# A change to a kernel

A Trainium2 kernel in raw Bass. Each change is traced through the code before it is run; then its result is given, and at the end why.

## The inputs

From the reference program:

~~~python
kernel_name = 'mk_cond_resid_d2_seqx_r4_ebd33e'
_drawn_inputs = setup_inputs
def setup_inputs(seed: int=0):
    np.random.seed(seed)
    _w = jnp.asarray
    def _rec_inputs():
        import jax
        import jax.numpy as jnp
        _rk = jax.random.key(seed)
        x = 7.22e-05 + 1 * jax.random.normal(jax.random.fold_in(_rk, 1), (8, 512, 256), jnp.float32)
        _lenS = 512 - jax.random.randint(jax.random.fold_in(_rk, 7), (8,), 0, max(1, 512 // 4) + 1, jnp.int32)
        _lenS2 = 512 - jax.random.randint(jax.random.fold_in(_rk, 8), (8,), 0, max(1, 512 // 4) + 1, jnp.int32)
        cond_8 = jax.random.uniform(jax.random.fold_in(_rk, 11), (8, 8), jnp.float32, 0.0, 0.999837)
        return (x, cond_8)
    x, cond_8 = _rec_inputs()
    def _L0_cond_setup():
        import jax, jax.numpy as jnp
        import numpy as np
        key = jax.random.key(seed)
        k1, k2, k3, k4, k5 = jax.random.split(key, 5)
        B, N, T, O, G = (32, 64, 256, 256, 8)
        x = jax.random.normal(k1, (B, N, T), dtype=jnp.float32)
        y = jax.random.uniform(k2, (B, G), dtype=jnp.float32)
        weight = jax.random.normal(k3, (G, O, T), dtype=jnp.float32) * (1.0 / np.sqrt(T))
        mask = jax.random.uniform(k4, (O, T), dtype=jnp.float32)
        bias = jax.random.normal(k5, (O,), dtype=jnp.float32)
        return {'x': x, 'y': y, 'weight': weight, 'mask': mask, 'bias': bias}
    _L0_cond_all = _L0_cond_setup()
    _L0_cond_in = {k: v for k, v in _L0_cond_all.items() if k in ('weight', 'mask', 'bias')}
    del _L0_cond_all
    def _L1_cond_setup():
        import jax, jax.numpy as jnp
        import numpy as np
        R = 16
        ALPHA = 32.0
        SCALING = ALPHA / R
        key = jax.random.key(seed)
        ks = jax.random.split(key, 6)
        B, T, C, O, E = (16, 375, 256, 256, 8)
        x = jax.random.normal(ks[0], (B, T, C), dtype=jnp.float32)
        w = jax.random.uniform(ks[1], (B, E), dtype=jnp.float32)
        W_base = jax.random.normal(ks[2], (O, C), dtype=jnp.float32) * 0.02
        b_base = jax.random.normal(ks[3], (O,), dtype=jnp.float32) * 0.02
        As = jax.random.normal(ks[4], (E, R, C), dtype=jnp.float32) * 0.02
        Bs = jax.random.normal(ks[5], (E, O, R), dtype=jnp.float32) * 0.02
        return {'x': x, 'w': w, 'W_base': W_base, 'b_base': b_base, 'As': As, 'Bs': Bs}
    _L1_cond_all = _L1_cond_setup()
    _L1_cond_in = {k: v for k, v in _L1_cond_all.items() if k in ('W_base', 'b_base', 'As', 'Bs')}
    del _L1_cond_all
    return {'x': x, 'cond_8': cond_8, 'L0_cond_weight': _L0_cond_in['weight'], 'L0_cond_mask': _L0_cond_in['mask'], 'L0_cond_bias': _L0_cond_in['bias'], 'L1_cond_W_base': _L1_cond_in['W_base'], 'L1_cond_b_base': _L1_cond_in['b_base'], 'L1_cond_As': _L1_cond_in['As'], 'L1_cond_Bs': _L1_cond_in['Bs']}
def setup_inputs(seed=0):
    import zlib
    import numpy as np
    out = dict(_drawn_inputs(seed))
    spreads = {}
    factors = {'L1_cond_b_base': 5.545}
    for name, (base, spread) in spreads.items():
        noise = np.random.default_rng([zlib.crc32(name.encode()), seed]).standard_normal(out[name].shape)
        drawn = base * np.exp(spread * noise) if base else spread * noise
        out[name] = jnp.asarray(drawn.astype(out[name].dtype))
    for name, factor in factors.items():
        out[name] = (out[name] * factor).astype(out[name].dtype)
    return out
~~~

## The kernel

This version passes the check below.

~~~python
import concourse.bass as bass
from concourse import mybir
from contextlib import ExitStack
def conditional_residual_kernel(nc: bass.Bass, head: bass.AP, rest: bass.AP, packs: bass.AP, factors_A: bass.AP,
                                factors_B: bass.AP,
                                base: bass.AP, rows: bass.AP, xT: bass.AP, outT: bass.AP):
    f32 = mybir.dt.float32
    f32r = mybir.dt.float32r
    bf16 = mybir.dt.bfloat16
    ALU = mybir.AluOpType
    ACT = mybir.ActivationFunctionType
    P = 128
    NB, _, XW = xT.shape
    NT = 2
    TOK = XW // NT
    C = base.shape[1] // NT
    H = P
    NG = 8
    TB = P // NG
    KQ = 2
    TQ = KQ * TB
    NQ = C // TQ
    MIXW = P
    EXPW = KQ * C
    PACKW = EXPW + NT * TQ
    SCALING = 32.0 / 16
    SINGLE = 4
    XBUF = 4
    W1BUF = 4
    WARM = 28
    assert packs.shape == (NQ - 1, P, PACKW)
    OB0, OB1, OA, OBT = NB, NB + NT, NB + 2 * NT, NB + 2 * NT + C
    cut = MIXW + C
    with ExitStack() as ctx:
        def sb(name, shape, dt=f32):
            return ctx.enter_context(nc.sbuf_tensor(name, shape, dt))
        def pb(name, shape):
            return ctx.enter_context(nc.psum_tensor(name, shape, f32))
        def sem(name):
            return ctx.enter_context(nc.semaphore(name))
        packs_sb = sb("packs_sb", [P, MIXW + NQ * PACKW])
        mix = packs_sb[:, 0:MIXW]
        def pack(q):
            at = MIXW + q * PACKW
            return (packs_sb[:, at:at + EXPW].rearrange("p (k c) -> p k c", k=KQ),
                    packs_sb[:, at + EXPW:at + PACKW].rearrange("p (j t) -> p j t", j=NT))
        lora_sb = sb("lora_sb", [P, OBT + C])
        cond_er = lora_sb[:, 0:NB]
        bias0 = lora_sb[:, OB0:OB0 + NT]
        bias1 = lora_sb[:, OB1:OB1 + NT]
        A_er = lora_sb[:, OA:OA + C]
        B_er = lora_sb[:, OBT:OBT + C]
        base_sb = sb("base_sb", [P, NT, C])
        rows_sb = sb("rows_sb", [P, NT + 1, C])
        base_rows = rows_sb[:, 0:NT, :]
        bias0_row = rows_sb[:, NT, :]
        x_sb = sb("x_sb", [P, NB, NT, TOK])
        warm = sb("warm", [P, 128], bf16)
        table_sb = sb("table_sb", [P, 1])
        ident = sb("ident", [P, P])
        row_products = sb("row_products", [P, C])
        A_bias0 = sb("A_bias0", [P, 1])
        bias_sum = sb("bias_sum", [P, NT])
        base_bias0 = sb("base_bias0", [P, NT])
        low_bias = sb("low_bias", [P, NB])
        bias_sb = sb("bias_sb", [P, NT, NB])
        A_hi = sb("A_hi", [P, C], f32r)
        A_lo = sb("A_lo", [P, C], f32r)
        B_hi = sb("B_hi", [P, NB, C], f32r)
        B_lo = sb("B_lo", [P, NB, C], f32r)
        W1 = sb("W1", [P, W1BUF, NT, C])
        W1_hi = sb("W1_hi", [P, W1BUF, NT, C], f32r)
        W1_lo = sb("W1_lo", [P, W1BUF, NT, C], f32r)
        W0 = sb("W0", [P, NB, NT, C])
        W0_hi = sb("W0_hi", [P, 2, NT, C], f32r)
        W0_lo = sb("W0_lo", [P, 2, NT, C], f32r)
        M_hi = sb("M_hi", [P, 2, NT, C], f32r)
        M_lo = sb("M_lo", [P, 2, NT, C], f32r)
        def diagonal(b):
            return W0[:, b].rearrange("p j (k c) -> p (j k) c", k=NT)[:, 0:2 * NT:NT + 1, :]
        x_hi = sb("x_hi", [P, XBUF, NT, TOK], f32r)
        x_lo = sb("x_lo", [P, XBUF, NT, TOK], f32r)
        out_sb = sb("out_sb", [P, 2, NT, TOK])
        ps_out = [pb(f"ps_out{i}", [P, TOK]) for i in range(2 * NT)]
        ps_merge = [pb(f"ps_merge{i}", [P, NT, C]) for i in range(2)]
        ps_lora = [pb(f"ps_lora{i}", [P, NT, C]) for i in range(2)]
        ps_mix = ps_out
        ps_first = ps_lora + ps_merge
        ps_last = ps_lora[0][:, 0, :]
        ps_bias = ps_out[3][:, 0:NT * NB].rearrange("p (j b) -> p j b", j=NT)
        ps_row = ps_out[3][:, C:2 * C]
        mix_in, lora_arrived, base_in, rows_in = sem("mix_in"), sem("lora_arrived"), sem("base_in"), sem("rows_in")
        B_arrived = sem("B_arrived")
        pack_in = [sem(f"pack_in{q}") for q in range(NQ)]
        x_in = [sem(f"x_in{b}") for b in range(NB)]
        warm_set, ident_zero, ident_done = sem("warm_set"), sem("ident_zero"), sem("ident_done")
        base_done, dots_done, low_done, fixed_done = sem("base_done"), sem("dots_done"), sem("low_done"), sem("fixed_done")
        row_done, bias_mm, bias_done, bhi_done, blo_done = sem("row_done"), sem("bias_mm"), sem("bias_done"), sem("bhi_done"), sem("blo_done")
        ahi_done, alo_done = sem("ahi_done"), sem("alo_done")
        lora_mm, w1_done, w1hi_done, w1lo_done = sem("lora_mm"), sem("w1_done"), sem("w1hi_done"), sem("w1lo_done")
        mix_mm, w0_done, w0hi_done, w0lo_done = sem("mix_mm"), sem("w0_done"), sem("w0hi_done"), sem("w0lo_done")
        ramp_hi, ramp_first, ramp_lo = sem("ramp_hi"), sem("ramp_first"), sem("ramp_lo")
        eye_first, eye_second, eye_done = sem("eye_first"), sem("eye_second"), sem("eye_done")
        merge_mm, mhi_done, mlo_done = sem("merge_mm"), sem("mhi_done"), sem("mlo_done")
        xhi_done, xlo_done = sem("xhi_done"), sem("xlo_done")
        apply_mm = sem("apply_mm")
        out_done = [sem(f"out_done{j}") for j in range(NT)]
        last_done = sem("last_done")
        stored = [[sem(f"stored{i}{j}") for j in range(NT)] for i in range(2)]
        block = ctx.enter_context(nc.Block())
        @block.sync
        def _(sp):
            sp.dma_start(lora_sb[:, 0:OBT], factors_A).then_inc(lora_arrived, 16)
            sp.dma_start(packs_sb[:, 0:cut], head).then_inc(mix_in, 16)
            sp.dma_start(packs_sb[:, cut:MIXW + PACKW], rest).then_inc(pack_in[0], 16)
            for q in range(1, NQ):
                at = MIXW + q * PACKW
                sp.dma_start(packs_sb[:, at:at + PACKW], packs[q - 1]).then_inc(pack_in[q], 16)
            for b in range(NB):
                sp.dma_start(x_sb[:, b], xT[b].rearrange("p (j n) -> p j n", j=NT)).then_inc(x_in[b], 16)
                if b == 0:
                    sp.dma_start(rows_sb[:, :, :], rows.rearrange("p (j c) -> p j c", j=NT + 1)).then_inc(rows_in, 16)
            for b in range(NB):
                for j in range(NT):
                    if b < NB - 1 or j < NT - 1:
                        sp.wait_ge(out_done[j], b + 1)
                        sp.dma_start(outT[b, j], out_sb[:, b % 2, j, :]).then_inc(stored[b % 2][j], 16)
            sp.wait_ge(last_done, 1)
            sp.dma_start(outT[NB - 1, 1, :, 0:TOK // 2],
                         out_sb[:, 1, 1, 0:TOK // 2]).then_inc(stored[1][1], 16)
            sp.wait_ge(out_done[1], NB)
            sp.dma_start(outT[NB - 1, 1, :, TOK // 2:TOK],
                         out_sb[:, 1, 1, TOK // 2:TOK]).then_inc(stored[1][1], 16)
            for i in range(2):
                for j in range(NT):
                    sp.wait_ge(stored[i][j], 16 * (NB // 2 + (i == 1 and j == 1)))
        @block.gpsimd
        def _(pool):
            pool.memset(ident[:, :], 0.0).then_inc(ident_zero, 1)
            pool.wait_ge(ident_zero, 1)
            pool.affine_select(out=ident[:, :], in_=ident[:, :], compare_op=ALU.not_equal, fill=1.0,
                               base=0, pattern=[[-1, P]], channel_multiplier=1).then_inc(ident_done, 1)
            pool.wait_ge(ident_done, 1)
            pool.wait_ge(base_in, 16)
            for j in range(NT):
                diag = base_sb[:, j, j * P:(j + 1) * P]
                pool.tensor_tensor(diag, diag, ident[:, :], ALU.add).then_inc(base_done, 1)
            def w1_lo(b):
                pool.wait_ge(w1hi_done, b + 1)
                if b >= W1BUF:
                    pool.wait_ge(merge_mm, b - W1BUF + 1)
                pool.tensor_tensor(W1_lo[:, b % W1BUF], W1[:, b % W1BUF], W1_hi[:, b % W1BUF].bitcast(f32),
                                   ALU.subtract).then_inc(w1lo_done, 1)
            def w0_lo(b):
                pool.wait_ge(w0hi_done, b - 1)
                pool.wait_ge(merge_mm, b - 1)
                pool.tensor_tensor(W0_lo[:, b % 2], W0[:, b], W0_hi[:, b % 2].bitcast(f32),
                                   ALU.subtract).then_inc(w0lo_done, 1)
            def eye(b):
                pool.tensor_tensor(diagonal(b), diagonal(b), ident[:, :].unsqueeze(1).to_broadcast([P, NT, P]),
                                   ALU.add).then_inc(eye_done, 1)
            w1_lo(0)
            w1_lo(1)
            w1_lo(2)
            pool.wait_ge(w0_done, NQ // 2)
            pool.tensor_tensor(W0[:, 0:2, 0, 0:H], W0[:, 0:2, 0, 0:H], ident[:, :].unsqueeze(1).to_broadcast([P, 2, P]),
                               ALU.add).then_inc(eye_first, 1)
            pool.wait_ge(ramp_hi, 1)
            pool.tensor_tensor(W0_lo[:, :, :, 0:H], W0[:, 0:2, :, 0:H], W0_hi[:, :, :, 0:H].bitcast(f32),
                               ALU.subtract).then_inc(ramp_first, 1)
            w1_lo(3)
            pool.wait_ge(w0_done, NQ)
            pool.wait_ge(xlo_done, 1)
            eye(2)
            eye(3)
            w0_lo(2)
            eye(4)
            w0_lo(3)
            for b in range(4, NB):
                if b + 1 < NB:
                    eye(b + 1)
                w0_lo(b)
                w1_lo(b)
        @block.scalar
        def _(act):
            def b_hi(b):
                nc.scalar.activation(B_hi[:, b], B_er, ACT.Copy,
                                     scale=cond_er[:, b:b + 1]).then_inc(bhi_done, 1)
            def w1_hi(b):
                act.wait_ge(w1_done, b + 1 if b < SINGLE else b // 2 * 2 + 2)
                if b >= W1BUF:
                    act.wait_ge(merge_mm, b - W1BUF + 1)
                nc.scalar.activation(W1_hi[:, b % W1BUF], W1[:, b % W1BUF], ACT.Copy).then_inc(w1hi_done, 1)
            def w0_hi(b):
                act.wait_ge(eye_done, b - 1)
                act.wait_ge(merge_mm, b - 1)
                nc.scalar.activation(W0_hi[:, b % 2], W0[:, b], ACT.Copy).then_inc(w0hi_done, 1)
            def m_hi(b):
                act.wait_ge(merge_mm, b + 1)
                if b >= 2:
                    act.wait_ge(apply_mm, 2 * (b - 1))
                nc.scalar.activation(M_hi[:, b % 2], ps_merge[b % 2][:, :, :], ACT.Copy).then_inc(mhi_done, 1)
            def split_x_hi(b):
                act.wait_ge(x_in[b], 16)
                if b >= XBUF:
                    act.wait_ge(apply_mm, 2 * (b - XBUF + 1))
                nc.scalar.activation(x_hi[:, b % XBUF], x_sb[:, b], ACT.Copy).then_inc(xhi_done, 1)
            def out0(b):
                act.wait_ge(apply_mm, 2 * b + 1)
                if b == 0:
                    act.wait_ge(bias_done, 1)
                if b >= 2:
                    act.wait_ge(stored[b % 2][0], 16 * (b // 2))
                nc.scalar.activation(out_sb[:, b % 2, 0, :], ps_out[b % 2 * NT][:, :], ACT.Identity,
                                     bias=bias_sb[:, 0, b:b + 1]).then_inc(out_done[0], 1)
            act.dma_start(lora_sb[:, OBT:OBT + C], factors_B).then_inc(B_arrived, 16)
            act.wait_ge(warm_set, 1)
            nc.scalar.activation(table_sb[:, :], warm[:, 0:1], ACT.Copy)
            act.dma_start(base_sb[:, :, :], base.rearrange("p (j o) -> p j o", j=NT)).then_inc(base_in, 16)
            act.wait_ge(B_arrived, 16)
            act.wait_ge(lora_arrived, 16)
            for b in range(NB):
                b_hi(b)
            w1_hi(0)
            w1_hi(1)
            w1_hi(2)
            act.wait_ge(eye_first, 1)
            nc.scalar.activation(W0_hi[:, 0:2, :, 0:H], W0[:, 0:2, :, 0:H], ACT.Copy).then_inc(ramp_hi, 1)
            w1_hi(3)
            split_x_hi(0)
            act.wait_ge(rows_in, 16)
            act.wait_ge(w0_done, NQ)
            nc.scalar.activation(ps_row, bias0_row, ACT.Copy).then_inc(row_done, 1)
            for b in range(2):
                act.wait_ge(eye_second, 1)
                nc.scalar.activation(W0_hi[:, b, :, H:C], W0[:, b, :, H:C], ACT.Copy).then_inc(ramp_hi, 1)
            m_hi(0)
            split_x_hi(1)
            w0_hi(2)
            m_hi(1)
            for b in range(NB):
                if b + 3 < NB:
                    w0_hi(b + 3)
                if b + 2 < NB:
                    split_x_hi(b + 2)
                if 4 <= b + 3 < NB:
                    w1_hi(b + 3)
                if b + 2 < NB:
                    m_hi(b + 2)
                out0(b)
            b = NB - 1
            act.wait_ge(apply_mm, 2 * b + 2)
            act.wait_ge(stored[b % 2][1], 16 * (b // 2))
            nc.scalar.activation(out_sb[:, b % 2, 1, 0:TOK // 2], ps_out[b % 2 * NT + 1][:, 0:TOK // 2], ACT.Identity,
                                 bias=bias_sb[:, 1, b:b + 1]).then_inc(last_done, 1)
        @block.vector
        def _(dve):
            nc.vector.memset(warm[:, :], 0.0).then_inc(warm_set, 1)
            def b_lo(b):
                dve.wait_ge(bhi_done, b + 1)
                nc.vector.scalar_tensor_tensor(out=B_lo[:, b], in0=B_er, scalar=cond_er[:, b:b + 1],
                                               in1=B_hi[:, b].bitcast(f32),
                                               op0=ALU.mult, op1=ALU.subtract).then_inc(blo_done, 1)
            def w1(b):
                dve.wait_ge(lora_mm, b + 1)
                nc.vector.tensor_tensor(W1[:, b], ps_first[b][:, :, :], base_sb[:, :, :],
                                        ALU.add).then_inc(w1_done, 1)
            def w1_pair(b):
                dve.wait_ge(lora_mm, SINGLE + (b - SINGLE) // 2 + 1)
                dve.wait_ge(w1lo_done, b - W1BUF + 2)
                at = b % W1BUF
                for j in range(NT):
                    nc.vector.tensor_tensor(W1[:, at:at + 2, j, :], ps_lora[j][:, :, :],
                                            base_sb[:, j, :].unsqueeze(1).to_broadcast([P, 2, C]),
                                            ALU.add).then_inc(w1_done, 1)
            def w0(q):
                dve.wait_ge(mix_mm, q + 1)
                dve.wait_ge(pack_in[q], 16)
                ts = slice(q * TQ, (q + 1) * TQ)
                nc.vector.tensor_tensor(
                    W0[:, :, :, ts].rearrange("p b j t -> p j b t"),
                    ps_mix[q % 4][:, :].rearrange("p (j b t) -> p j b t", j=NT, t=TQ),
                    pack(q)[1].unsqueeze(2).to_broadcast([P, NT, NB, TQ]),
                    ALU.mult).then_inc(w0_done, 1)
            def split_x_lo(b):
                dve.wait_ge(xhi_done, b + 1)
                if b >= XBUF:
                    dve.wait_ge(apply_mm, 2 * (b - XBUF + 1))
                nc.vector.tensor_tensor(x_lo[:, b % XBUF], x_sb[:, b], x_hi[:, b % XBUF].bitcast(f32),
                                        ALU.subtract).then_inc(xlo_done, 1)
            def m_lo(b):
                dve.wait_ge(mhi_done, b + 1)
                if b >= 2:
                    dve.wait_ge(apply_mm, 2 * (b - 1))
                nc.vector.tensor_tensor(M_lo[:, b % 2], ps_merge[b % 2][:, :, :], M_hi[:, b % 2].bitcast(f32),
                                        ALU.subtract).then_inc(mlo_done, 1)
            def out1(b):
                dve.wait_ge(apply_mm, 2 * b + 2)
                if b >= 2:
                    dve.wait_ge(stored[b % 2][1], 16 * (b // 2))
                nc.vector.tensor_scalar(out_sb[:, b % 2, 1, :], ps_out[b % 2 * NT + 1][:, :],
                                        bias_sb[:, 1, b:b + 1], None, ALU.add).then_inc(out_done[1], 1)
            def dot(row, out):
                return nc.vector.tensor_tensor_reduce(out=row_products[:, :], in0=row, in1=ps_row, scale=1.0,
                                                      scalar=0.0, op0=ALU.mult, op1=ALU.add, accum_out=out)
            def ramp_low(b):
                dve.wait_ge(ramp_hi, b + 2)
                nc.vector.tensor_tensor(W0_lo[:, b, :, H:C], W0[:, b, :, H:C], W0_hi[:, b, :, H:C].bitcast(f32),
                                        ALU.subtract).then_inc(ramp_lo, 1)
            dve.wait_ge(lora_arrived, 16)
            nc.vector.tensor_scalar(A_hi[:, :], A_er, SCALING, None, ALU.mult).then_inc(ahi_done, 1)
            dve.wait_ge(ahi_done, 1)
            nc.vector.scalar_tensor_tensor(out=A_lo[:, :], in0=A_er, scalar=SCALING, in1=A_hi[:, :].bitcast(f32),
                                           op0=ALU.mult, op1=ALU.subtract).then_inc(alo_done, 1)
            dve.wait_ge(B_arrived, 16)
            for b in range(4):
                b_lo(b)
            dve.wait_ge(base_done, NT)
            w1(0)
            b_lo(4)
            b_lo(5)
            w1(1)
            w0(0)
            w1(2)
            w0(1)
            w0(2)
            w0(3)
            w1(3)
            w0(4)
            w0(5)
            w0(6)
            w0(7)
            dve.wait_ge(w0_done, NQ)
            nc.vector.tensor_tensor(W0[:, 0:2, 1, H:C], W0[:, 0:2, 1, H:C], ident[:, :].unsqueeze(1).to_broadcast([P, 2, P]),
                                    ALU.add).then_inc(eye_second, 1)
            b_lo(6)
            ramp_low(0)
            ramp_low(1)
            split_x_lo(0)
            b_lo(7)
            m_lo(0)
            dve.wait_ge(row_done, 1)
            dve.wait_ge(rows_in, 16)
            dot(A_er, A_bias0[:, :]).then_inc(dots_done, 1)
            dve.wait_ge(dots_done, 1)
            nc.vector.tensor_scalar(low_bias[:, :], cond_er, A_bias0[:, :], SCALING,
                                    ALU.mult, ALU.mult).then_inc(low_done, 1)
            nc.vector.tensor_tensor(bias_sum[:, :], bias0, bias1, ALU.add).then_inc(fixed_done, 1)
            m_lo(1)
            split_x_lo(1)
            dve.wait_ge(bias_mm, 1)
            for j in range(NT):
                dve.wait_ge(dots_done, 1 + j)
                dot(base_rows[:, j, :], base_bias0[:, j:j + 1]).then_inc(dots_done, 1)
            dve.wait_ge(dots_done, 1 + NT)
            dve.wait_ge(fixed_done, 1)
            for j in range(NT):
                last = nc.vector.tensor_scalar(bias_sb[:, j, :], ps_bias[:, j, :], base_bias0[:, j:j + 1],
                                               bias_sum[:, j:j + 1], ALU.add, ALU.add)
            last.then_inc(bias_done, 1)
            dve.wait_ge(bias_done, 1)
            for b in range(1, NB):
                out1(b - 1)
                if b + 1 < NB:
                    split_x_lo(b + 1)
                    m_lo(b + 1)
                if b == 1 or b == 3:
                    w1_pair(b + 3)
            b = NB - 1
            dve.wait_ge(apply_mm, 2 * b + 3)
            dve.wait_ge(stored[b % 2][1], 16 * (b // 2))
            nc.vector.tensor_scalar(out_sb[:, b % 2, 1, TOK // 2:TOK], ps_last,
                                    bias_sb[:, 1, b:b + 1], None, ALU.add).then_inc(out_done[1], 1)
        @block.tensor
        def _(pe):
            def product(out, terms, lo_ready=None, mid_ready=None):
                for n, (hi_l, _, hi_r, _) in enumerate(terms):
                    nc.tensor.matmul(out, hi_l, hi_r, start=(n == 0), stop=False)
                if mid_ready is not None:
                    pe.wait_ge(*mid_ready)
                for hi_l, _, _, lo_r in terms:
                    nc.tensor.matmul(out, hi_l, lo_r, start=False, stop=False)
                if lo_ready is not None:
                    pe.wait_ge(*lo_ready)
                for n, (_, lo_l, hi_r, _) in enumerate(terms):
                    mm = nc.tensor.matmul(out, lo_l, hi_r, start=False, stop=(n == len(terms) - 1))
                return mm
            def lora_first():
                def term(b, j, left, right, first=False, last=False):
                    return nc.tensor.matmul(ps_lora[b][:, j, :], left[:, j * P:(j + 1) * P], right[:, b],
                                            start=first, stop=last)
                pe.wait_ge(ahi_done, 1)
                pe.wait_ge(bhi_done, 1)
                term(0, 0, A_hi, B_hi, first=True)
                pe.wait_ge(alo_done, 1)
                term(0, 0, A_lo, B_hi)
                pe.wait_ge(bhi_done, 2)
                term(1, 0, A_hi, B_hi, first=True)
                term(1, 0, A_lo, B_hi)
                pe.wait_ge(blo_done, 1)
                term(0, 0, A_hi, B_lo, last=True)
                term(0, 1, A_hi, B_hi, first=True)
                term(0, 1, A_lo, B_hi)
                term(0, 1, A_hi, B_lo, last=True).then_inc(lora_mm, 1)
                pe.wait_ge(blo_done, 2)
                term(1, 0, A_hi, B_lo, last=True)
                term(1, 1, A_hi, B_hi, first=True)
                term(1, 1, A_lo, B_hi)
                term(1, 1, A_hi, B_lo, last=True).then_inc(lora_mm, 1)
            def lora(b):
                pe.wait_ge(blo_done, b + 1)
                for j in range(NT):
                    cols = slice(j * P, (j + 1) * P)
                    mm = product(ps_first[b][:, j, :],
                                 [(A_hi[:, cols], A_lo[:, cols], B_hi[:, b], B_lo[:, b])])
                mm.then_inc(lora_mm, 1)
            def lora_pair(b):
                pe.wait_ge(blo_done, b + 2)
                pe.wait_ge(w1_done, b)
                both = slice(b, b + 2)
                for j in range(NT):
                    cols = slice(j * P, (j + 1) * P)
                    mm = product(ps_lora[j][:, :, :], [(A_hi[:, cols], A_lo[:, cols], B_hi[:, both], B_lo[:, both])])
                mm.then_inc(lora_mm, 1)
            def mixed(q):
                if q == 0:
                    pe.wait_ge(mix_in, 16)
                else:
                    pe.wait_ge(pack_in[q], 16)
                if q >= 4:
                    pe.wait_ge(w0_done, q - 3)
                dst = ps_mix[q % 4][:, :].rearrange("p (j b k t) -> p j b k t", j=NT, k=KQ, t=TB)
                for k in range(KQ):
                    if q == 0 and k == 1:
                        pe.wait_ge(pack_in[0], 16)
                    for j in range(NT):
                        mm = nc.tensor.matmul(dst[:, j, :, k, :], pack(q)[0][:, k, j * P:(j + 1) * P], mix,
                                              start=True, stop=True)
                mm.then_inc(mix_mm, 1)
            def merge_half(b, i, lo_ready):
                rows = slice(i * P, (i + 1) * P)
                return product(ps_merge[b % 2][:, i, :],
                               [(W0_hi[:, b % 2, j, rows], W0_lo[:, b % 2, j, rows],
                                 W1_hi[:, b % W1BUF, j], W1_lo[:, b % W1BUF, j]) for j in range(NT)], lo_ready)
            def merge(b):
                pe.wait_ge(w0hi_done, b - 1)
                pe.wait_ge(w1lo_done, b + 1)
                pe.wait_ge(mlo_done, b - 1)
                for i in range(NT):
                    mm = merge_half(b, i, (w0lo_done, b - 1))
                mm.then_inc(merge_mm, 1)
            def apply(b):
                pe.wait_ge(mhi_done, b + 1)
                pe.wait_ge(xhi_done, b + 1)
                m_lo_ready = (mlo_done, b + 1)
                for i in range(NT):
                    if b >= 2:
                        pe.wait_ge(out_done[i], b - 1)
                    if b == 1 and i == 1:
                        pe.wait_ge(bias_done, 1)
                    cols = slice(i * P, (i + 1) * P)
                    whole = b < NB - 1 or i < NT - 1
                    for n in [slice(0, TOK)] if whole else [slice(0, TOK // 2), slice(TOK // 2, TOK)]:
                        bank = ps_out[b % 2 * NT + i][:, n] if n.start == 0 else ps_last
                        product(bank, [(M_hi[:, b % 2, j, cols], M_lo[:, b % 2, j, cols],
                                        x_hi[:, b % XBUF, j, n], x_lo[:, b % XBUF, j, n]) for j in range(NT)],
                                m_lo_ready if i == 0 else None,
                                (xlo_done, b + 1) if i == 0 else None).then_inc(apply_mm, 1)
            pe.wait_ge(warm_set, 1)
            for _ in range(WARM):
                nc.tensor.matmul(ps_merge[0][:, 0, 0:P], warm[:, :], warm[:, :], start=True, stop=True)
            lora_first()
            lora(2)
            lora(3)
            for q in range(NQ):
                mixed(q)
            for b in range(2):
                pe.wait_ge(ramp_hi, 1)
                pe.wait_ge(w1lo_done, b + 1)
                pe.wait_ge(w1_done, b + 3)
                merge_half(b, 0, (ramp_first, 1))
            lora_pair(4)
            for b in range(2):
                pe.wait_ge(ramp_hi, 2 + b)
                merge_half(b, 1, (ramp_lo, 1 + b)).then_inc(merge_mm, 1)
            pe.wait_ge(w0_done, NQ)
            apply(0)
            pe.wait_ge(low_done, 1)
            for i in range(NT):
                mm = nc.tensor.matmul(ps_bias[:, i, :], B_er[:, i * P:(i + 1) * P], low_bias[:, :],
                                      start=True, stop=True)
            mm.then_inc(bias_mm, 1)
            for b in range(1, NB):
                if b + 1 < NB:
                    merge(b + 1)
                apply(b)
                if b == 2:
                    lora_pair(6)
def kernel(x, cond_8, L0_cond_weight, L0_cond_mask, L0_cond_bias,
           L1_cond_W_base, L1_cond_b_base, L1_cond_As, L1_cond_Bs):
    import numpy as np
    import concourse.bacc as bacc
    from concourse.bass_utils import run_bass_kernel_spmd
    P = 128
    x, cond, weight, mask, bias0, base, bias1, As, Bs = (
        np.asarray(a) for a in (x, cond_8, L0_cond_weight, L0_cond_mask, L0_cond_bias,
                                L1_cond_W_base, L1_cond_b_base, L1_cond_As, L1_cond_Bs))
    NB, TOK, C = x.shape
    G = weight.shape[0]
    NT = C // P
    TB = P // G
    R = As.shape[1]
    def halves(a):
        return np.ascontiguousarray(a.reshape(NT, P, -1).transpose(1, 0, 2).reshape(P, -1))
    KQ = 2
    TQ = KQ * TB
    NQ = C // TQ
    mix = np.zeros((G, TB, NB, TB), cond.dtype)
    for t in range(TB):
        mix[:, t, :, t] = cond.T
    experts = weight.reshape(G, C, NQ, KQ, TB).transpose(0, 4, 2, 3, 1).reshape(P, NQ, KQ * C)
    masks = mask.reshape(NT, P, NQ, TQ).transpose(1, 2, 0, 3).reshape(P, NQ, NT * TQ)
    packs = np.concatenate([mix.reshape(P, P), np.concatenate([experts, masks], axis=2).reshape(P, -1)], axis=1)
    A_er = As.reshape(G * R, C)
    lora = np.concatenate([np.repeat(cond.T, R, axis=0), halves(bias0[:, None]), halves(bias1[:, None]),
                           A_er, Bs.transpose(0, 2, 1).reshape(G * R, C)], axis=1)
    rows = np.concatenate([halves(base), np.broadcast_to(bias0, (P, C))], axis=1)
    xT = np.ascontiguousarray(x.transpose(0, 2, 1).reshape(NB, NT, P, TOK).transpose(0, 2, 1, 3).reshape(NB, P, NT * TOK))
    cut = P + C
    first = P + packs.shape[1] // NQ - P // NQ
    arrays = {"head": packs[:, :cut], "rest": packs[:, cut:first],
              "packs": packs[:, first:].reshape(P, NQ - 1, -1).transpose(1, 0, 2),
              "factors_A": lora[:, :-C], "factors_B": lora[:, -C:], "base": halves(base.T), "rows": rows, "xT": xT}
    arrays = {n: np.ascontiguousarray(a) for n, a in arrays.items()}
    nc = bacc.Bacc("TRN2", target_bir_lowering=False, num_devices=1)
    f32 = mybir.dt.float32
    args = [nc.dram_tensor(f"{n}_dram", a.shape, f32, kind="ExternalInput").ap() for n, a in arrays.items()]
    outT = nc.dram_tensor("outT_dram", (NB, NT, P, TOK), f32, kind="ExternalOutput").ap()
    conditional_residual_kernel(nc, *args, outT)
    r = run_bass_kernel_spmd(nc, [{f"{n}_dram": a for n, a in arrays.items()}], core_ids=[0])
    got = np.asarray(r.results[0]["outT_dram"])
    return np.ascontiguousarray(got.reshape(NB, C, TOK).transpose(0, 2, 1))
~~~

## The check

Each version is built for the chip and then run in the instruction-level simulator with its race detector on. The run must end, and the outputs must be finite and agree with the reference within bounds. A version can fail by a data race, a semaphore race, a deadlock, NaN or inf, wrong values, a read of memory that it has not written, or a refusal by the build. The simulator fills memory that was never written with NaN and refuses most reads of bytes that still belong to an earlier tile.

## Change 1, to the kernel above

~~~diff
--- before.py
+++ after.py
@@ -105,7 +105,7 @@
         xhi_done, xlo_done = sem("xhi_done"), sem("xlo_done")
         apply_mm = sem("apply_mm")
         out_done = [sem(f"out_done{j}") for j in range(NT)]
-        last_done = sem("last_done")
+        last_done, end_done = sem("last_done"), sem("end_done")
         stored = [[sem(f"stored{i}{j}") for j in range(NT)] for i in range(2)]
         block = ctx.enter_context(nc.Block())
         @block.sync
@@ -129,11 +129,11 @@
             sp.dma_start(outT[NB - 1, 1, :, 0:TOK // 2],
                          out_sb[:, 1, 1, 0:TOK // 2]).then_inc(stored[1][1], 16)
             sp.wait_ge(out_done[1], NB)
-            sp.dma_start(outT[NB - 1, 1, :, TOK // 2:TOK],
-                         out_sb[:, 1, 1, TOK // 2:TOK]).then_inc(stored[1][1], 16)
+            sp.dma_start(outT[NB - 1, 1, :, TOK // 2:TOK - P],
+                         out_sb[:, 1, 1, TOK // 2:TOK - P]).then_inc(stored[1][1], 16)
             for i in range(2):
                 for j in range(NT):
-                    sp.wait_ge(stored[i][j], 16 * (NB // 2 + (i == 1 and j == 1)))
+                    sp.wait_ge(stored[i][j], 16 * (NB // 2 + (2 if i == 1 and j == 1 else 0)))
         @block.gpsimd
         def _(pool):
             pool.memset(ident[:, :], 0.0).then_inc(ident_zero, 1)
@@ -253,6 +253,11 @@
             act.wait_ge(stored[b % 2][1], 16 * (b // 2))
             nc.scalar.activation(out_sb[:, b % 2, 1, 0:TOK // 2], ps_out[b % 2 * NT + 1][:, 0:TOK // 2], ACT.Identity,
                                  bias=bias_sb[:, 1, b:b + 1]).then_inc(last_done, 1)
+            act.wait_ge(apply_mm, 2 * b + 3)
+            nc.scalar.activation(out_sb[:, b % 2, 1, TOK - P:TOK], ps_last[:, P:2 * P], ACT.Identity,
+                                 bias=bias_sb[:, 1, b:b + 1]).then_inc(end_done, 1)
+            act.wait_ge(end_done, 1)
+            act.dma_start(outT[b, 1, :, TOK - P:TOK], out_sb[:, b % 2, 1, TOK - P:TOK]).then_inc(stored[1][1], 16)
         @block.vector
         def _(dve):
             nc.vector.memset(warm[:, :], 0.0).then_inc(warm_set, 1)
@@ -369,7 +374,7 @@
             b = NB - 1
             dve.wait_ge(apply_mm, 2 * b + 3)
             dve.wait_ge(stored[b % 2][1], 16 * (b // 2))
-            nc.vector.tensor_scalar(out_sb[:, b % 2, 1, TOK // 2:TOK], ps_last,
+            nc.vector.tensor_scalar(out_sb[:, b % 2, 1, TOK // 2:TOK - P], ps_last[:, 0:P],
                                     bias_sb[:, 1, b:b + 1], None, ALU.add).then_inc(out_done[1], 1)
         @block.tensor
         def _(pe):
~~~

### Trace

1. The diff, hunk by hunk.
 - Semaphores: `end_done` is added next to `last_done`.
 - sync: the second tail store shrinks from columns 256:512 to 256:384 of `outT[7, 1]`. The final wait on `stored[1][1]` goes from 16*(4+1)=80 to 16*(4+2)=96.
 - scalar: after the `last_done` activation come a wait on `apply_mm` 17, an activation from `ps_last[:, 128:256]` into `out_sb[:, 1, 1, 384:512]` that increments `end_done`, a wait on `end_done`, and a DMA issued from the scalar queue that adds 16 to `stored[1][1]`.
 - vector: the last `tensor_scalar` narrows to `ps_last[:, 0:128]` into `out_sb[:, 1, 1, 256:384]`.

2. Shapes. XW = 1024, NT = 2, TOK = 512, C = 256, P = 128, NB = 8. `ps_last = ps_lora[0][:, 0, :]` is [128, 256], so the slices 0:128 and 128:256 are in range and together cover it. They map to tokens 256:384 and 384:512. The DVE output is 128 columns from a 128-column input, and the ACT output is the same. The token ranges 0:256, 256:384 and 384:512 cover the row once. Coverage and values are right.

3. Operand legality. ACT may read fp32 PSUM and write SBUF. `bias_sb[:, 1, 7:8]` is the [P, 1] bias already used by the activation above it. The DMA is SBUF to DRAM on the scalar queue, which the kernel already uses for `factors_B` and `base`. Nothing here gives the build a reason to refuse.

4. Does `apply_mm` reach 17? Batches 0 to 6 give two increments each, which is 14. Batch 7 gives one for i = 0 (15), then i = 1 gives two: n = 0:256 makes 16 and n = 256:512 makes 17. ACT waits for 2*7+2 = 16, then 2*7+3 = 17. The seventeenth increment is attached to the final matmul of the `ps_last` product, and matmuls complete in program order. Both ACT and DVE therefore see finished sums, and the read-after-write closes.

5. Can the tail deadlock? PE needs `out_done[1]` >= 6 for batch 7, i = 1, which `out1(5)` supplies. It needs nothing from the new ACT instructions, which are the last on their queue. sync waits for `last_done`, then `out_done[1]` >= 8: `out1(0)` to `out1(6)` give 7 and the narrowed DVE instruction gives the eighth. No cycle is formed.

6. Count on `stored[1][1]`. Full stores for b = 1, 3, 5 give 48. The sync stores of 0:256 and 256:384 bring 80, and the ACT store brings 96. The last wait is 16*(4+2) = 96, the full total, so it cannot pass with any part outstanding even though two queues contribute. The other three `stored` semaphores get four stores each, 64 as awaited.

7. Can an early completion from the new DMA satisfy the `>= 48` wait on DVE falsely? The new DMA follows `act.wait_ge(stored[b % 2][1], 16 * (b // 2))` on ACT, so 48 has already been reached by the three older stores. The sync store of 0:256 follows `last_done`, behind that same wait. Only b = 1, 3, 5 can make up 48. The semaphore suspicion closes on that ACT wait.

8. SBUF hazards. ACT overwrites `out_sb[:, 1, 1, 384:512]`, last read by the b = 5 store. The ACT wait for 48 covers that. The DVE write to 256:384 is disjoint, and so is the earlier ACT write. The DMA read of 384:512 waits for `end_done`, carried by the producing activation. sync no longer reads those columns. The DRAM slices are disjoint.

9. PSUM on the new pair. How large is `ps_lora[0]`? [128, 2, 256] fp32 is 2048 bytes per partition, exactly one bank. `ps_last[:, 0:128]` is bytes 0:512 and `ps_last[:, 128:256]` is bytes 512:1024 of the same bank, on all four quadrants. DVE reads the first after `dve.wait_ge(apply_mm, 2 * b + 3)`, and ACT reads the second after `act.wait_ge(apply_mm, 2 * b + 3)`. Both are released by the same increment.

10. Does anything order the two reads? ACT waits on neither `out_done[1]` nor any other signal of the last DVE instruction. DVE waits on `apply_mm` and `stored[1][1]` >= 48, never on `end_done`. `last_done` goes only to sync. No ordering exists in either direction.

11. Might timing keep them apart? ACT's preceding activation reads 256 columns of `ps_out[3]` from count 16, while PE runs the six 256-column matmuls of the last product. ACT is either waiting when 17 arrives or starts shortly after, and each read lasts over a hundred cycles. Overlap is likely, and nothing prevents it.

12. Do disjoint columns or read-only accesses excuse the pair? The Trainium skill's page on PSUM, the Partial Sum Buffer, says that ScalarE and VectorE accesses to one bank and quadrant at once raise `PSUM_COLLISION`, reads against reads and disjoint columns included, with mostly wrong data for the readers. Neither excuse holds.

13. Did the old tail have this pair? It had ACT on `ps_out[3]` and DVE on `ps_last` in `ps_lora[0]`, two different banks. Elsewhere ACT and DVE share a bank only in sequence: for example, `m_lo` waits for `mhi_done`, `dot` waits for `row_done`, and the ACT write of `ps_row` waits for `w0_done` 8. The new pair is the only same-bank pair of these two engines left without an edge.

14. Other neighbours. The first ACT tail read uses `ps_out[3]` while PE writes `ps_lora[0]`, separate banks as before. No PE write follows the seventeenth increment, so neither engine meets a write there.

15. Weighing. Arithmetic, coverage, counts and SBUF ordering all close. What remains is the unordered ACT and DVE access to the `ps_lora[0]` bank, missing an edge on every schedule. The forecast is a PSUM bank conflict reported as a data race at the tail. The remaining doubt is whether the detector counts two reads as a conflict.

Verdict before the run: it fails with a data race (chance of passing: 13 in 100).

### Result

The version failed with a data race.

~~~text
PsumBankConflict: PSUM bank conflict (core 0): DVE READ(ps_lora0) and the earlier Activation READ(ps_lora0) both use PSUM bank 6, partitions 0-31, and nothing orders them: the earlier instruction is Activation instruction #55 and engine DVE is only synchronized with Activation instructions through #51.
Prior Instruction I-302 : ACT Activation wait:S[apply_mm]>=17 out=[dt.float32@out_sb_set+1920:[[2048, 128], [1, 128]]] in=[dt.float32@ps_lora0_set+128:[[512, 128], [1, 128]], dt.float32@bias_sb_set+15:[[16, 128], [1, 1]], 1, 0] func=ActivationFunctionType.Identity  update:S[end_done]++1
Current Instruction I-455 : DVE TensorScalarPtr wait:S[stored11]>=48 out=[dt.float32@out_sb_set+1792:[[2048, 128], [1, 128]]] in=[dt.float32@ps_lora0_set:[[512, 128], [1, 128]], dt.float32@bias_sb_set+15:[[16, 128], [1, 1]]] op0=AluOpType.add reverse0=False op1=AluOpType.bypass reverse1=False apply_transpose=False is_tensor_scalar_addr=False is_scalar_tensor_tensor=False is_tensor_tensor_scan=False negate_second_output=False  update:S[out_done1]++1
~~~

## Trying a fix

Step 10 found this fault: Activation I-302 and DVE I-455 both read `ps_lora0`, bank 6. DVE knows Activation only through #51, not #55, and ACT knows nothing of I-455. One edge suffices: I-455 already raises `out_done[1]` to 8, so ACT can wait for it.

~~~diff
--- before.py
+++ after.py
@@ -255,4 +255,5 @@
                                  bias=bias_sb[:, 1, b:b + 1]).then_inc(last_done, 1)
             act.wait_ge(apply_mm, 2 * b + 3)
+            act.wait_ge(out_done[1], NB)
             nc.scalar.activation(out_sb[:, b % 2, 1, TOK - P:TOK], ps_last[:, P:2 * P], ACT.Identity,
                                  bias=bias_sb[:, 1, b:b + 1]).then_inc(end_done, 1)
~~~

Seven `out1` calls and the last DVE instruction raise `out_done[1]` to exactly 8, so the ACT read follows the DVE read's completion. DVE never waits on `end_done` or on the ACT store, so no cycle arises. The `stored[1][1]` total stays 96, and the new store's increment now also follows the DVE wait for 48. Both engines and queues keep their shares. A second, hidden fault is the small remaining risk. Chance of passing: 95 in 100.

The patched version passed the check.

The run confirms that one wait, ACT on `out_done[1]` reaching 8, is enough for the check; the patched version was not run on a chip. It cures the fault, because the ACT read now follows the completed DVE read. It gives up the overlap of these two reads, while the split and the separate store stay. The reverse edge, `dve.wait_ge(end_done, 1)` before DVE's last instruction, would also order them; no run tested it.

## Why change 1 failed

The rule, from the Trainium skill's page on PSUM, is that accesses by two engines to one bank and quadrant need ordering, even two reads of disjoint columns. Before the change no order between ACT and DVE was needed for their tail reads, since these were in different banks.

A chip would be at risk too: the page measured ScalarE-read against VectorE-read collisions raising `PSUM_COLLISION` and returning mostly wrong data when they overlap. This kernel's overlap on a chip was not run.

The trace in hindsight. The forecast was right. Steps 9 and 10 decided it, and step 12 supplied the rule that excuses neither reads nor disjoint columns. The counts hold on recounting: 14 + 1 + 2 = 17 on `apply_mm`, 48 + 32 + 16 = 96 on `stored[1][1]`, and six matmuls in the last product. Step 11's "Overlap is likely" is a guess about timing that the finding does not need. The result settles the doubt left in step 15: the detector does count two reads as a conflict. The patched version keeps both reads in that bank and passes with one more wait, so the missing edge alone was the fault.

To carry over. When two of TensorE, ScalarE and VectorE access PSUM, check that the accesses lie in different banks or quadrants, or that waits, direct or through another engine, order one after the other. A shared wait on the producing matmul orders neither read against the other.
